# A change to a kernel

A Trainium2 kernel in Tile. Each change is traced through the code before it is run; then its result is given, and at the end why.

## The inputs

From the reference program:

~~~python
kernel_name = 'mk_adj_preln_d4_adj_256_d86bb6'
~~~

The reference program's inputs, by name, type and shape:

~~~text
x: float32 [128, 64, 256]
adj: float32 [64, 64]
L0_gnn_W1: float32 [512, 256]
L0_gnn_b1: float32 [512]
L0_gnn_g1: float32 [512]
L0_gnn_be1: float32 [512]
L0_gnn_W2: float32 [256, 512]
L0_gnn_b2: float32 [256]
L0_gnn_g2: float32 [256]
L0_gnn_be2: float32 [256]
L1_gnn_Wg0: float32 [256, 256]
L1_gnn_bg0: float32 [256]
L1_gnn_Wg1: float32 [256, 256]
L1_gnn_bg1: float32 [256]
L1_gnn_Wih: float32 [4, 1024, 256]
L1_gnn_Whh: float32 [4, 1024, 256]
L1_gnn_bih: float32 [4, 1024]
L1_gnn_bhh: float32 [4, 1024]
L2_gnn_Wqkv: float32 [256, 768]
L2_gnn_Wo: float32 [256, 256]
L3_gnn_W: float32 [256, 768]
~~~

## The kernel

This version passes the check below.

~~~python
from contextlib import ExitStack
import concourse.bass as bass
import concourse.tile as tile
from concourse import mybir
from concourse.masks import make_identity
from concourse._compat import with_exitstack
F32 = mybir.dt.float32
AF = mybir.ActivationFunctionType
OP = mybir.AluOpType
AX = mybir.AxisListType
P = 128
EPS = 1e-5
NEG = -1e30
@with_exitstack
def kernel_body(
    ctx: ExitStack,
    tc: tile.TileContext,
    x: bass.AP,
    adj: bass.AP,
    adj_t: bass.AP,
    w1t: bass.AP,
    w2t: bass.AP,
    bn1: bass.AP,
    bn2: bass.AP,
    wg0: bass.AP,
    wg1: bass.AP,
    bg0: bass.AP,
    bg1: bass.AP,
    wih_t: bass.AP,
    whh_t: bass.AP,
    bih: bass.AP,
    bhh: bass.AP,
    wqkv: bass.AP,
    wo: bass.AP,
    w3: bass.AP,
    out: bass.AP,
):
    nc = tc.nc
    B, T, D = x.shape
    H0 = w1t.shape[1]
    KD = D // P
    KH = H0 // P
    G = 4 * D
    KG = G // P
    SKIP = wih_t.shape[0]
    HEADS = 4
    HD = D // HEADS
    CH = 512
    NJ = CH // P
    NB = CH // T
    NCH = B * T // CH
    SUP = 2
    assert 2 * T == P and D == 2 * P and HD * 2 == P and NCH % SUP == 0
    xr = x.rearrange("b t d -> (b t) d").rearrange("(c j p) d -> c p j d", j=NJ, p=P)
    outr = out.rearrange("b t d -> (b t) d").rearrange("(c j p) d -> c p j d", j=NJ, p=P)
    const = ctx.enter_context(tc.tile_pool(name="const", bufs=1))
    res = ctx.enter_context(tc.tile_pool(name="res", bufs=1))
    psum = ctx.enter_context(tc.tile_pool(name="psum", bufs=8, space=bass.MemoryType.PSUM))
    small = ctx.enter_context(tc.tile_pool(name="small", bufs=4))
    def pool(name, bufs, side="left"):
        stack = ExitStack()
        return stack.enter_context(tc.tile_pool(name=name, bufs=bufs, side=side,
                                                reuse_waits="tile")), stack.close
    def bank(name):
        return psum.tile([P, CH], F32, tag="ps", name=name)
    ident = const.tile([P, P], F32, name="ident")
    make_identity(nc, ident)
    mhalf = const.tile([P, 8], F32, name="mhalf")
    nc.vector.memset(mhalf, -0.5)
    def rsqrt(dst, src, eps):
        nc.gpsimd.tensor_scalar(dst, src, eps, None, op0=OP.add)
        nc.gpsimd.tensor_tensor(dst, dst, mhalf[:, : dst.shape[1]], OP.pow)
    adj_bd = const.tile([P, P], F32, name="adj_bd")
    adjt_bd = const.tile([P, P], F32, name="adjt_bd")
    nc.vector.memset(adj_bd, 0.0)
    nc.vector.memset(adjt_bd, 0.0)
    ahat_t = const.tile([P, P], F32, name="ahat_t")
    mask2 = const.tile([P, T], F32, name="mask2")
    mask3 = const.tile([P, 2 * T], F32, name="mask3")
    bn1_sb = const.tile([P, 3, KH], F32, name="bn1_sb")
    bn2_sb = const.tile([P, 3, KD], F32, name="bn2_sb")
    def degrees(setup):
        an = setup.tile([P, P], F32, name="an")
        ant = setup.tile([P, P], F32, name="ant")
        nc.vector.tensor_add(an, adj_bd, ident)
        nc.vector.tensor_add(ant, adjt_bd, ident)
        deg = setup.tile([P, 4], F32, name="deg")
        dg = setup.tile([P, P], F32, name="dg")
        nc.vector.tensor_mul(dg, an, ident)
        nc.vector.tensor_reduce(deg[:, 0:1], ant, AX.X, OP.add)
        nc.vector.tensor_reduce(deg[:, 1:2], an, AX.X, OP.add)
        nc.vector.tensor_reduce(deg[:, 2:3], dg, AX.X, OP.add)
        nc.vector.tensor_add(deg[:, 3:4], deg[:, 0:1], deg[:, 1:2])
        nc.vector.tensor_sub(deg[:, 3:4], deg[:, 3:4], deg[:, 2:3])
        dinv = setup.tile([P, 1], F32, name="dinv")
        rsqrt(dinv, deg[:, 3:4], 0.0)
        return an, dinv
    def normalized(setup, an, dinv):
        rows = setup.tile([P, P], F32, name="rows")
        nc.vector.tensor_scalar(rows, an, dinv, None, op0=OP.mult)
        pt = bank("pt_ahat")
        nc.tensor.transpose(pt[:, :P], rows, ident)
        nc.vector.tensor_scalar(ahat_t, pt[:, :P], dinv, None, op0=OP.mult)
    def masks(setup):
        causal = setup.tile([P, P], F32, name="causal")
        nc.gpsimd.affine_select(
            out=causal, in_=adj_bd, pattern=[[-1, P]], compare_op=OP.is_ge, fill=NEG, base=0,
            channel_multiplier=1,
        )
        for e in range(2):
            r = slice(e * T, (e + 1) * T)
            nc.vector.tensor_copy(mask2[r, :], causal[r, r])
            for i in range(2):
                nc.vector.tensor_scalar(mask3[r, i * T : (i + 1) * T], adj_bd[r, r], 0.0, NEG,
                                        op0=OP.is_equal, op1=OP.mult)
    def keep_busy(n, name):
        ps = bank(f"idle_{name}")
        for i in range(n):
            nc.tensor.transpose(ps[:, :P], ident, ident)
    def ln_stats(src, name):
        st = small.tile([P, NJ, 6], F32, tag="ln_st", name=f"st_{name}")
        mv = small.tile([P, NJ, 2], F32, tag="ln_mv", name=f"mv_{name}")
        for j in range(NJ):
            nc.vector.bn_stats(st[:, j, :], src[:, j, :])
            nc.vector.bn_aggr(mv[:, j, :], st[:, j, :])
        rstd = small.tile([P, NJ], F32, tag="ln_rstd", name=f"rstd_{name}")
        rsqrt(rstd, mv[:, :, 1], EPS)
        return mv, rstd
    def ln_apply(dst, src, mv, rstd, name):
        nmr = small.tile([P, NJ], F32, tag="ln_nmr", name=f"nmr_{name}")
        nc.vector.scalar_tensor_tensor(nmr, mv[:, :, 0], -1.0, rstd, op0=OP.mult, op1=OP.mult)
        for j in range(NJ):
            nc.scalar.activation(dst[:, j, :], src[:, j, :], AF.Relu, bias=nmr[:, j : j + 1],
                                 scale=rstd[:, j : j + 1])
    def layernorm_relu(dst, src, name):
        ln_apply(dst, src, *ln_stats(src, name), name)
    def half(r):
        return slice(r * T, (r + 1) * T)
    def aggregate(src, mat, name):
        banks = [bank(f"agg{e}_{name}").rearrange("p (k j t) -> p k j t", j=NJ, t=T) for e in range(2)]
        for j in range(NJ):
            for k in range(KD):
                for i in range(2):
                    for e in range(2):
                        f = slice(k * P + i * T, k * P + (i + 1) * T)
                        nc.tensor.matmul(banks[e][half(i), k, j, :], src[half(e), j, f],
                                         mat[half(e), half(e)], start=True, stop=True)
        return [ps.rearrange("p k j t -> p (k j) t") for ps in banks]
    def to_channels(dst, src, name):
        for k in range(KD):
            ps = bank(f"tc{k}_{name}")
            pv = ps.rearrange("p (t e r n) -> p t r e n", t=NJ // 2, e=2, r=2)
            for j in range(NJ):
                nc.tensor.transpose(pv[:, j // 2, j % 2], src[:, j, k * P : (k + 1) * P], ident)
            if k % 2 == 0:
                nc.vector.tensor_copy(dst[:, k, :], ps)
            else:
                nc.scalar.copy(dst[:, k, :], ps)
    def to_tokens(src, name):
        banks = [bank(f"at{h}_{name}") for h in range(NJ // 2)]
        for j in range(NJ):
            for k in range(KD):
                f = j % 2 * D + k * P
                nc.tensor.transpose(banks[j // 2][:, f : f + P], src(k, j), ident)
        return banks
    Q = P // 32
    dram = ctx.enter_context(tc.tile_pool(name="dram", bufs=4, space=bass.MemoryType.DRAM))
    def put(mid, name):
        far = dram.tile([P, Q, CH * KD // Q], F32, tag="far", name=f"far_{name}")
        nc.sync.dma_start(far, mid)
        return far
    def get(dst, far):
        src = far.rearrange("(a t) b n -> b t a n", a=Q)
        for b in range(Q):
            nc.sync.dma_start(dst[b * 32 : (b + 1) * 32], src[b])
    def add_squares(dst, base, src):
        for h in range(2):
            q = slice(h * Q // 2, (h + 1) * Q // 2)
            def part(a):
                return a.rearrange("p j (k q c) -> p q (j k) c", k=KD, q=Q)[:, q]
            nc.vector.tensor_add(part(dst), part(base), src[:, q].rearrange("p q (n c) -> p q n c", c=32))
    def bn_params(stats, bn, pool, name):
        n = stats.shape[1]
        mv = pool.tile([P, n, 2], F32, name=f"mv_{name}")
        sc = pool.tile([P, n], F32, name=f"sc_{name}")
        sh = pool.tile([P, n], F32, name=f"sh_{name}")
        for m in range(n):
            one = slice(m, m + 1)
            nc.vector.bn_aggr(mv[:, m, :], stats[:, m, :, :].rearrange("p c s -> p (c s)"))
            rsqrt(sc[:, one], mv[:, m, 1:2], EPS)
            nc.vector.tensor_mul(sc[:, one], sc[:, one], bn[:, 1, one])
            nc.vector.tensor_mul(sh[:, one], mv[:, m, 0:1], sc[:, one])
            nc.vector.tensor_sub(sh[:, one], bn[:, 2, one], sh[:, one])
        return sc, sh
    st2 = const.tile([P, KD, NCH, 6], F32, name="st2")
    z2 = {}
    wqk_sb = const.tile([P, KD, D], F32, name="wqk_sb")
    wvo_sb = const.tile([P, KD, D], F32, name="wvo_sb")
    nc1 = const.tile([P, KD, P], F32, name="nc1")
    c2 = const.tile([P, D], F32, name="c2")
    z1b, close_z1b = pool("z1b", 1)
    w0, close_w0 = pool("w0", 1)
    l0, close_l0 = pool("l0", 2)
    setup, close_setup = pool("setup", 1, "right")
    w1_sb = w0.tile([P, KD, H0], F32, name="w1_sb")
    st1 = w0.tile([P, KH, NCH, 6], F32, name="st1")
    z1, hs, aggs = {}, {}, {}
    def load0(c):
        xt = l0.tile([P, NJ, D], F32, tag="xt", name=f"xt_{c}", bufs=3)
        nc.sync.dma_start(xt, xr[c])
        hs[c] = l0.tile([P, NJ, D], F32, tag="h", name=f"h_{c}")
        return xt
    def norm0(c):
        xt = load0(c)
        layernorm_relu(hs[c], xt, f"a{c}")
    def aggregate0(c):
        aggs[c] = l0.tile([P, KD, CH], F32, tag="agg", name=f"agg_{c}")
        dst = aggs[c].rearrange("p k (j e t) -> p e (k j) t", e=2, t=T)
        for e, ps in enumerate(aggregate(hs.pop(c), ahat_t, f"a{c}")):
            if e == 0:
                nc.vector.tensor_copy(dst[:, e], ps)
            else:
                nc.scalar.copy(dst[:, e], ps)
    def product1(c):
        agg = aggs.pop(c)
        lo = res.tile([P, KD, CH], F32, tag=f"r{c}", name=f"z1a_{c}")
        hi = z1b.tile([P, KH - KD, CH], F32, tag=f"z{c}", name=f"z1b_{c}")
        z1[c] = [lo[:, m, :] for m in range(KD)] + [hi[:, m, :] for m in range(KH - KD)]
        for m in range(KH):
            if c == 0 and 2 * m == KH:
                aggregate0(1)
                ln_apply(hs[2], *stats2, "a2")
            ps = bank(f"z1_{c}_{m}")
            for k in range(KD):
                nc.tensor.matmul(ps, w1_sb[:, k, m * P : (m + 1) * P], agg[:, k, :],
                                 start=(k == 0), stop=(k == KD - 1))
            nc.scalar.activation(z1[c][m], ps, AF.Identity, bias=bn1_sb[:, 0, m : m + 1])
            nc.vector.bn_stats(st1[:, m, c, :], z1[c][m])
        z2[c] = lo
    def product2(chunks, by_block):
        h1 = {c: l0b.tile([P, KH, CH], F32, tag="h1", name=f"h1_{c}") for c in chunks}
        banks = {(c, m): bank(f"z2_{c}_{m}") for c in chunks for m in range(KD)}
        for k in range(KH):
            for c in chunks:
                nc.scalar.activation(h1[c][:, k, :], z1[c][k], AF.Relu, bias=sh1[:, k : k + 1],
                                     scale=sc1[:, k : k + 1])
        order = [(c, m, k) for c in chunks for m in range(KD) for k in range(KH)]
        for c, m, k in sorted(order, key=lambda o: o[2]) if by_block else order:
            nc.tensor.matmul(banks[c, m], w2_sb[:, k, m * P : (m + 1) * P], h1[c][:, k, :],
                             start=(k == 0), stop=(k == KH - 1))
        for c in chunks:
            for m in range(KD):
                nc.vector.tensor_scalar(z2[c][:, m, :], banks[c, m], bn2_sb[:, 0, m : m + 1], None,
                                        op0=OP.add)
                nc.vector.bn_stats(st2[:, m, c, :], z2[c][:, m, :])
    with tc.manual_schedule(engines={mybir.EngineType.PE, mybir.EngineType.DVE,
                                     mybir.EngineType.Activation, mybir.EngineType.Pool,
                                     mybir.EngineType.SP}):
        for e in range(2):
            r = slice(e * T, (e + 1) * T)
            nc.sync.dma_start(adj_bd[r, r], adj)
            nc.scalar.dma_start(adjt_bd[r, r], adj_t)
        xts = [l0.tile([P, NJ, D], F32, tag="xt", name=f"xt_{c}", bufs=3) for c in range(2)]
        nc.sync.dma_start(xts[0][:, : NJ // 2], xr[0][:, : NJ // 2])
        nc.scalar.dma_start(xts[0][:, NJ // 2 :], xr[0][:, NJ // 2 :])
        nc.gpsimd.dma_start(w1_sb, w1t.rearrange("(k p) f -> p k f", p=P))
        nc.sync.dma_start(xts[1], xr[1])
        for c in range(2):
            hs[c] = l0.tile([P, NJ, D], F32, tag="h", name=f"h_{c}")
        nc.sync.dma_start(bn1_sb, bn1)
        an, dinv = degrees(setup)
        keep_busy(20, "a")
        mv, rstd = ln_stats(xts[0], "a0")
        normalized(setup, an, dinv)
        keep_busy(16, "b")
        ln_apply(hs[0], xts[0], mv, rstd, "a0")
        mv, rstd = ln_stats(xts[1], "a1")
        aggregate0(0)
        ln_apply(hs[1], xts[1], mv, rstd, "a1")
        keep_busy(8, "c")
        xt = load0(2)
        stats2 = xt, *ln_stats(xt, "a2")
        product1(0)
    tc.no_sync_barrier()
    with tc.manual_schedule(engines={mybir.EngineType.PE}):
        nc.gpsimd.dma_start(bn2_sb, bn2)
        masks(setup)
        close_setup()
        l0b, close_l0b = pool("l0b", 2, "right")
        w2_sb = l0b.tile([P, KH, D], F32, name="w2_sb", bufs=1)
        nc.gpsimd.dma_start(w2_sb, w2t.rearrange("(k p) f -> p k f", p=P))
        for c in range(1, NCH):
            if c + 1 < NCH:
                aggregate0(c + 1)
            if c + 2 < NCH:
                norm0(c + 2)
            product1(c)
        sc1, sh1 = bn_params(st1, bn1_sb, w0, "bn1")
        product2([0, 1], True)
        close_l0()
        stage, close_stage = pool("stage", 1)
        wqkv_sb = stage.tile([P, KD, 3 * D], F32, name="wqkv_sb")
        wo_sb = stage.tile([P, KD, D], F32, name="wo_sb")
        bg0_sb = stage.tile([P, D], F32, name="bg0_sb")
        bg1_sb = stage.tile([P, D], F32, name="bg1_sb")
        wg1_st = stage.tile([P, KD, D], F32, name="wg1_st")
        nc.sync.dma_start(wqkv_sb, wqkv.rearrange("(k p) f -> p k f", p=P))
        nc.sync.dma_start(wo_sb, wo.rearrange("(k p) f -> p k f", p=P))
        nc.sync.dma_start(bg0_sb, bg0.partition_broadcast(P))
        nc.sync.dma_start(bg1_sb, bg1.partition_broadcast(P))
        nc.sync.dma_start(wg1_st, wg1.rearrange("(k p) f -> p k f", p=P))
        wt = stage.tile([P, 3 * KD, D], F32, name="wt")
        c1 = stage.tile([P, KD, P], F32, name="c1")
        def weight_transposes():
            for f in range(3 * KD):
                ps = bank(f"wt_{f}")
                for k in range(KD):
                    nc.tensor.transpose(ps[:, k * P : (k + 1) * P],
                                        wqkv_sb[:, k, f * P : (f + 1) * P], ident)
                nc.vector.tensor_copy(wt[:, f, :], ps[:, :D])
        def weight_products():
            for m in range(KD):
                ps = bank(f"c1_{m}")
                nc.tensor.matmul(ps[:, :P], bg0_sb[:, m * P : (m + 1) * P], adjt_bd, start=True,
                                 stop=True)
                nc.scalar.copy(c1[:, m, :], ps[:, :P])
                nc.scalar.mul(nc1[:, m, :], ps[:, :P], -1.0)
            for a in range(KD):
                for dst, lhs, rhs in ((wqk_sb, 0, wt[:, KD : 2 * KD, :]), (wvo_sb, 2 * KD, wo_sb)):
                    ps = bank(f"wp_{a}_{lhs}")
                    for f in range(KD):
                        nc.tensor.matmul(ps[:, :D], wt[:, lhs + f, a * P : (a + 1) * P],
                                         rhs[:, f, :], start=(f == 0), stop=(f == KD - 1))
                    nc.scalar.copy(dst[:, a, :], ps[:, :D])
            ps = bank("c2")
            for k in range(KD):
                nc.tensor.matmul(ps[:, :D], c1[:, k, :], wg1_st[:, k, :], start=(k == 0),
                                 stop=(k == KD - 1))
            nc.vector.tensor_add(c2, ps[:, :D], bg1_sb)
        for c in range(2, NCH):
            product2([c], False)
        weight_transposes()
        sc2, sh2 = bn_params(st2, bn2_sb, const, "bn2")
        weight_products()
    close_stage()
    close_w0()
    close_z1b()
    close_l0b()
    xs = {}
    w1, close_w1 = pool("w1", 1)
    l1, close_l1 = pool("l1", 2)
    l1r, close_l1r = pool("l1r", 2, "right")
    wg0_sb = w1.tile([P, KD, D], F32, name="wg0_sb")
    wg1_sb = w1.tile([P, KD, D], F32, name="wg1_sb")
    nc.sync.dma_start(wg0_sb, wg0.rearrange("(k p) f -> p k f", p=P))
    nc.sync.dma_start(wg1_sb, wg1.rearrange("(k p) f -> p k f", p=P))
    bias = const.tile([P, SKIP, KG], F32, name="bias")
    bias2 = const.tile([P, SKIP, KG], F32, name="bias2")
    nc.sync.dma_start(bias, bih)
    nc.sync.dma_start(bias2, bhh)
    nc.vector.tensor_add(bias, bias, bias2)
    wih_sb, whh_sb = [], []
    for p in range(SKIP):
        wih_sb.append(w1.tile([P, KD, G], F32, name=f"wih_{p}"))
        whh_sb.append(w1.tile([P, KD, G], F32, name=f"whh_{p}") if p else None)
    def load_windows(p):
        nc.gpsimd.dma_start(wih_sb[p], wih_t[p].rearrange("(k p) f -> p k f", p=P))
        if p:
            nc.gpsimd.dma_start(whh_sb[p], whh_t[p].rearrange("(k p) f -> p k f", p=P))
    load_windows(0)
    load_windows(1)
    hTs = {}
    def convolutions(c):
        xt = l1.tile([P, NJ, D], F32, tag="xt", name=f"xt1_{c}", bufs=2)
        nc.sync.dma_start(xt, xr[c])
        y = l1r.tile([P, KD, CH], F32, tag="g", name=f"y_{c}", bufs=3)
        for m in range(KD):
            nc.vector.tensor_scalar(y[:, m, :], z2[c][:, m, :], sc2[:, m : m + 1],
                                    sh2[:, m : m + 1], op0=OP.mult, op1=OP.add)
        if c < SUP:
            banks = to_tokens(lambda k, j: y[:, k, j * P : (j + 1) * P], f"b{c}")
        else:
            mid = res.tile([P, Q, CH * KD // Q], F32, tag=f"r{c}", name=f"ym_{c}")
            for k in range(KD):
                nc.vector.transpose(
                    mid.rearrange("p b (j k c) -> p k j b c", j=NJ, k=KD)[:, k],
                    y[:, k, :].rearrange("p (j b t) -> p j b t", b=Q, t=32))
            far = put(mid, f"y{c}")
            dst = y.rearrange("p k (q n) -> p (k q) n", q=2)
            get(dst, far)
        yield
        xs[c] = res.tile([P, NJ, D], F32, tag=f"r{c}", name=f"xs_{c}")
        if c < SUP:
            for h, ps in enumerate(banks):
                t = slice(2 * h, 2 * h + 2)
                nc.vector.tensor_add(xs[c][:, t, :], xt[:, t, :],
                                     ps.rearrange("p (j d) -> p j d", d=D))
        else:
            add_squares(xs[c], xt, dst)
        stats = ln_stats(xs[c], f"b{c}")
        yield
        h = l1r.tile([P, NJ, D], F32, tag="g", name=f"h1_{c}", bufs=3)
        ln_apply(h, xs[c], *stats, f"b{c}")
        yield
        agg = l1r.tile([P, KD, CH], F32, tag="g", name=f"agg1_{c}", bufs=3)
        for e, ps in enumerate(aggregate(h, adjt_bd, f"b{c}")):
            nc.vector.tensor_copy(
                agg.rearrange("p k (j e t) -> p e (k j) t", e=2, t=T)[:, e], ps)
        yield
        v = l1r.tile([P, KD, CH], F32, tag="g", name=f"v1_{c}", bufs=3)
        for m in range(KD):
            ps = bank(f"v1_{c}_{m}")
            for k in range(KD):
                nc.tensor.matmul(ps, wg0_sb[:, k, m * P : (m + 1) * P], agg[:, k, :],
                                 start=(k == 0), stop=(k == KD - 1))
            nc.vector.tensor_tensor(v[:, m, :].rearrange("p (j n) -> p j n", n=P),
                                    ps.rearrange("p (j n) -> p j n", n=P),
                                    nc1[:, m, None, :].to_broadcast([P, NJ, P]), OP.max)
        yield
        u = l1r.tile([P, NJ, D], F32, tag="g", name=f"u1_{c}", bufs=3)
        for t in range(NJ // 2):
            ps = bank(f"u1_{c}_{t}").rearrange("p (j d) -> p j d", d=D)
            for i in range(2):
                j = 2 * t + i
                for k in range(KD):
                    nc.tensor.matmul(ps[:, i, :], v[:, k, j * P : (j + 1) * P], wg1_sb[:, k, :],
                                     start=(k == 0), stop=(k == KD - 1))
            nc.vector.tensor_add(u[:, 2 * t : 2 * t + 2, :], ps,
                                 c2[:, None, :].to_broadcast([P, 2, D]))
        yield
        hT = hTs[c // SUP][:, :, c % SUP * CH : (c % SUP + 1) * CH]
        for e, ps in enumerate(aggregate(u, adjt_bd, f"c{c}")):
            nc.scalar.activation(hT.rearrange("p k (n e) -> p e k n", e=2)[:, e],
                                 ps.rearrange("p (k j) t -> p k (j t)", k=KD), AF.Relu)
        yield
    def lstm(p, hT, nb, name):
        nw = T // p
        n = nb * nw
        hv = hT.rearrange("p k (j t e) -> p k j t e", t=T, e=2)
        wi, wh, bs = wih_sb[p - 1], whh_sb[p - 1], bias[:, p - 1, :]
        cell = [None] * KD
        hs = None
        for s in range(p):
            cols = slice(s, s + (nw - 1) * p + 1, p)
            last = s == p - 1
            hn = None if last else l1.tile([P, KD, CH], F32, tag="hs", name=f"hs_{name}_{s}")
            gates = (0, 1, 2, 3) if s else (0, 2, 3)
            done = []
            for c in range(KD):
                banks = {q: bank(f"g{q}_{name}_{s}_{c}") for q in gates}
                for q in gates:
                    o = slice((q * KD + c) * P, (q * KD + c + 1) * P)
                    for k in range(KD):
                        nc.tensor.matmul(
                            banks[q][:, :n].rearrange("p (j w e) -> p j w e", w=nw, e=2),
                            wi[:, k, o], hv[:, k, :, cols, :],
                            start=(k == 0), stop=(not s and k == KD - 1))
                for q in gates:
                    o = slice((q * KD + c) * P, (q * KD + c + 1) * P)
                    for k in range(KD if s else 0):
                        nc.tensor.matmul(banks[q][:, :n], wh[:, k, o], hs[:, k, :n],
                                         start=False, stop=(k == KD - 1))
                g = {}
                for q in gates:
                    t = l1.tile([P, CH], F32, tag=f"gate{q}", name=f"gate{q}_{name}_{s}_{c}")
                    g[q] = t[:, :n]
                    nc.scalar.activation(g[q], banks[q][:, :n], AF.Tanh if q == 2 else AF.Sigmoid,
                                         bias=bs[:, q * KD + c : q * KD + c + 1])
                if s:
                    nc.vector.tensor_mul(g[0], g[0], g[2])
                    nc.vector.tensor_mul(cell[c], cell[c], g[1])
                    nc.vector.tensor_add(cell[c], cell[c], g[0])
                else:
                    t = l1.tile([P, CH], F32, tag=f"cell{c}", name=f"cell{c}_{name}")
                    cell[c] = t[:, :n]
                    nc.vector.tensor_mul(cell[c], g[0], g[2])
                nc.scalar.activation(g[2], cell[c], AF.Tanh)
                done.append((g[3], g[2]))
                if not last:
                    nc.vector.tensor_mul(hn[:, c, :n], g[3], g[2])
                if not (last and c == KD - 1):
                    yield
            if last:
                for c, (o, t) in enumerate(done):
                    nc.vector.tensor_mul(hv[:, c, :, cols, :],
                                         o.rearrange("p (j w e) -> p j w e", w=nw, e=2),
                                         t.rearrange("p (j w e) -> p j w e", w=nw, e=2))
            hs = hn
        yield
    def residual(c, hT):
        i = c % SUP
        mid = l1r.tile([P, Q, CH * KD // Q], F32, tag="g", name=f"hm_{c}", bufs=3)
        for k in range(KD):
            for e in range(2):
                nc.vector.transpose(
                    mid.rearrange("p (e h) (j k c) -> p k e j h c", e=2, j=NJ, k=KD)[:, k, e],
                    hT[:, k, i * CH : (i + 1) * CH].rearrange("p (j h t e) -> p e j h t", e=2,
                                                              h=Q // 2, t=32)[:, e])
        far = put(mid, f"h{c}")
        yield
        dst = hT[:, i, :].rearrange("p (q n) -> p q n", q=Q)
        get(dst, far)
        yield
        add_squares(xs[c], xs[c], dst)
        yield
    def lstms(sc, hT):
        for p in range(1, SKIP + 1):
            per = NB * min(p, SUP)
            for i in range(SUP * NB // per):
                yield from lstm(p, hT[:, :, i * per * T : (i + 1) * per * T], per, f"{sc}_{p}_{i}")
    def new_hT(sc):
        hTs[sc] = l1r.tile([P, KD, SUP * CH], F32, tag="hT", name=f"hT_{sc}")
    st, steps = {}, {}
    def step(f):
        steps[f.__name__] = f
    def norm(c, l):
        st[c, "n" + l] = ln_stats(xs[c], f"n{l}_{c}")
    def apply(c, l, h):
        st[c, "h" + l] = h
        ln_apply(h, xs[c], *st.pop((c, "n" + l)), f"n{l}_{c}")
    def transposes(c, l, hT):
        st[c, "hT" + l] = hT
        to_channels(hT, st.pop((c, "h" + l)), f"n{l}_{c}")
    def early(c):
        norm(c, "2")
        yield
        apply(c, "2", l1r.tile([P, NJ, D], F32, tag="g", name=f"h2_{c}", bufs=3))
        yield
        if not c:
            new_hT(NCH // SUP)
        transposes(c, "2", hTs[NCH // SUP][:, :, c * CH : (c + 1) * CH])
        yield
    RESIDUAL = (0, 0, 0, 0, 3, 5)
    CONV = (1, 2, 3, 5, 7, 8), (7, 10, 11, 12, 13, 14, 15)
    AHEAD = 17
    FIRST = (0, 2, 4, 5, 6, 7, 8)
    EARLY = (1, 2, 7), (8, 9, 13)
    START = (0, 1, 0, 0, 1, 0, 1, 0, 1, 0, 1, 0, 1)
    with tc.manual_schedule(engines={mybir.EngineType.PE, mybir.EngineType.DVE, mybir.EngineType.Pool,
                                     mybir.EngineType.SP}):
        new_hT(0)
        convs = {c: convolutions(c) for c in range(NCH)}
        for n, i in enumerate(START):
            if n == 2:
                keep_busy(4, "d")
            if n == 5:
                keep_busy(30, "e")
            next(convs[i])
        load_windows(2)
        load_windows(3)
        last = NCH // SUP - 1
        for sc in range(last + 1):
            todo = {}
            def units(places, unit):
                for n in places:
                    todo.setdefault(n, []).append(unit)
            if sc:
                rs = [residual((sc - 1) * SUP + i, hTs[sc - 1]) for i in range(SUP)]
                for n, u in zip(RESIDUAL, rs * 3):
                    units([n], u)
            else:
                units([0], convs[1])
            if sc < last:
                units(CONV[0] if sc else FIRST, convs[(sc + 1) * SUP])
                units(CONV[1], convs[(sc + 1) * SUP + 1])
                new_hT(sc + 1)
            else:
                for i in range(SUP):
                    units(EARLY[i], early(i))
            if sc + 1 < last:
                units([AHEAD], convs[(sc + 2) * SUP])
            for n, _ in enumerate(lstms(sc, hTs[sc])):
                for u in todo.pop(n, ()):
                    next(u)
            assert not todo
    close_l1()
    close_w1()
    w2p, close_w2 = pool("w2", 1)
    l2, close_l2 = pool("l2", 2)
    w3_sb = w2p.tile([P, KD, 3 * D], F32, name="w3_sb")
    nc.sync.dma_start(w3_sb, w3.rearrange("(k p) f -> p k f", p=P))
    def project_v(dst, hT, w, first, name):
        for t in range(NJ // 2):
            ps = bank(f"v_{name}_{t}").rearrange("p (j d) -> p j d", d=D)
            for i in range(2):
                j = 2 * t + i
                for k in range(KD):
                    nc.tensor.matmul(ps[:, i, :], hT[:, k, j * P : (j + 1) * P],
                                     w[:, k, first : first + D], start=(k == 0),
                                     stop=(k == KD - 1))
            nc.scalar.copy(dst[:, 2 * t : 2 * t + 2, :], ps)
    def project_t(m, hT, w, name):
        ps = bank(f"p{m}_{name}")
        for k in range(KD):
            nc.tensor.matmul(ps, w[:, k, m * P : (m + 1) * P], hT[:, k, :],
                             start=(k == 0), stop=(k == KD - 1))
        return ps
    def shifted(s, n, name):
        mx = small.tile([P, n], F32, tag=f"mx{n}", name=f"mx_{name}")
        nc.vector.tensor_reduce(mx, s, AX.X, OP.max)
        nc.gpsimd.tensor_tensor(s, s, mx[:, :, None].to_broadcast([P, n, T]), OP.subtract)
    def sums(s, n, name):
        sm = small.tile([P, n], F32, tag=f"sm{n}", name=f"sm_{name}")
        nc.vector.tensor_reduce(sm, s, AX.X, OP.add)
        return sm
    def divided(s, sm, n, name):
        rs = small.tile([P, n], F32, tag=f"rs{n}", name=f"rs_{name}")
        nc.vector.reciprocal(rs, sm)
        nc.vector.tensor_mul(s, s, rs[:, :, None].to_broadcast([P, n, T]))
    def transposed(dst, src, n, name):
        for b in range(0, n, NJ):
            w = min(n - b, NJ)
            ps = bank(f"tr_{name}_{b}")
            for i in range(w):
                nc.tensor.transpose(
                    ps[:, i * P : (i + 1) * P],
                    src[:, 2 * (b + i) : 2 * (b + i) + 2, :].rearrange("p r t -> p (r t)"), ident)
            d = dst[:, b : b + w, :].rearrange("p j n -> p (j n)")
            if b == 0:
                nc.scalar.copy(d, ps[:, : w * P])
            else:
                nc.vector.tensor_copy(d, ps[:, : w * P])
    def columns(j, e):
        b = (j // 2 * 2 + e) * 2 + j % 2
        return slice(b * T, (b + 1) * T)
    def pairs(a, r):
        return a.rearrange("p (t r) d -> p r t d", r=2)[:, r]
    for l in "23":
        steps["norm" + l] = lambda c, l=l: norm(c, l)
        steps["apply" + l] = lambda c, l=l: apply(
            c, l, l2.tile([P, NJ, D], F32, tag="h", name=f"h{l}_{c}"))
        steps["chan" + l] = lambda c, l=l: transposes(
            c, l, l2.tile([P, KD, CH], F32, tag="hT", name=f"hT{l}_{c}"))
    @step
    def q2(c):
        st[c, "q2"] = q = l2.tile([P, KD, CH], F32, tag="q", name=f"q2_{c}")
        hT = st[c, "hT2"]
        nc.scalar.copy(q[:, 0, :], project_t(0, hT, wqk_sb, f"q2_{c}"))
        st[c, "q2b"] = project_t(1, hT, wqk_sb, f"q2_{c}")
    @step
    def copyq2(c):
        nc.vector.tensor_copy(st[c, "q2"][:, 1, :], st.pop((c, "q2b")))
    @step
    def v2(c):
        st[c, "v2"] = v = l2.tile([P, NJ, D], F32, tag="v", name=f"v2_{c}")
        project_v(v, st[c, "hT2"], wvo_sb, 0, f"2_{c}")
    @step
    def score2(c):
        q, hT = st.pop((c, "q2")), st.pop((c, "hT2"))
        ps = bank(f"s2_{c}")[:, : NJ * T].rearrange("p (j t) -> p j t", t=T)
        for j in range(NJ):
            for e in range(2):
                for k in range(KD):
                    nc.tensor.matmul(ps[half(e), j, :], q[:, k, columns(j, e)],
                                     hT[:, k, columns(j, e)], start=(k == 0), stop=(k == KD - 1))
        st[c, "s2"] = s = l2.tile([P, NJ, T], F32, tag="s2", name=f"s2_{c}")
        nc.vector.scalar_tensor_tensor(s, ps, float(D) ** -0.5,
                                       mask2[:, None, :].to_broadcast([P, NJ, T]),
                                       op0=OP.mult, op1=OP.add)
        shifted(s, NJ, f"2_{c}")
    @step
    def exp2(c):
        nc.scalar.activation(st[c, "s2"], st[c, "s2"], AF.Exp)
    @step
    def divide2(c):
        s = st[c, "s2"]
        divided(s, sums(s, NJ, f"2_{c}"), NJ, f"2_{c}")
    @step
    def turn2(c):
        st[c, "att2"] = att = l2.tile([P, NJ // 2, P], F32, tag="att2", name=f"att2_{c}")
        transposed(att, st.pop((c, "s2")), NJ // 2, f"2_{c}")
    @step
    def out2(c):
        att, v = st.pop((c, "att2")), st.pop((c, "v2"))
        ps = [bank(f"o2_{c}_{r}").rearrange("p (t d) -> p t d", d=D) for r in range(2)]
        for t in range(NJ // 2):
            for e in range(2):
                for r in range(2):
                    nc.tensor.matmul(ps[r][half(e), t, :], att[half(r), t, half(e)],
                                     v[half(r), 2 * t + e, :], start=True, stop=True)
        for r in range(2):
            nc.vector.tensor_add(pairs(xs[c], r), pairs(xs[c], r), ps[r])
    def qk3(c, m):
        if m == 0:
            st[c, "q3"] = l2.tile([P, KD, CH], F32, tag="q", name=f"q3_{c}")
            st[c, "k3"] = l2.tile([P, KD, CH], F32, tag="k", name=f"k3_{c}")
        hT = st[c, "hT3"]
        nc.scalar.copy(st[c, "q3"][:, m, :], project_t(m, hT, w3_sb, f"q3_{c}"))
        nc.vector.tensor_copy(st[c, "k3"][:, m, :], project_t(KD + m, hT, w3_sb, f"k3_{c}"))
    for m in range(KD):
        steps[f"qk{m}"] = lambda c, m=m: qk3(c, m)
    def scores(c):
        q, kk = st.pop((c, "q3")), st.pop((c, "k3"))
        st[c, "s3"] = s = l2.tile([P, NJ * HEADS, T], F32, tag="s3", name=f"s3_{c}")
        sv = s.rearrange("p (t m r j) k -> p r (t m) (j k)", m=KD, r=2, j=2)
        ps = [bank(f"s3_{c}_{r}").rearrange("p (t m j k) -> p t m j k", m=KD, j=2, k=T)
              for r in range(2)]
        for m in range(KD):
            for j in range(NJ):
                for e in range(2):
                    for r in range(2):
                        nc.tensor.matmul(ps[r][half(e), j // 2, m, j % 2, :],
                                         q[half(r), m, columns(j, e)],
                                         kk[half(r), m, columns(j, e)], start=True, stop=True)
        return s, sv, [p.rearrange("p t m j k -> p (t m) (j k)") for p in ps]
    def masked(sv, ps):
        nc.vector.scalar_tensor_tensor(sv, ps, float(HD) ** -0.5,
                                       mask3[:, None, :].to_broadcast([P, ps.shape[1], 2 * T]),
                                       op0=OP.mult, op1=OP.add)
    @step
    def score3(c):
        s, sv, ps = scores(c)
        for r in range(2):
            masked(sv[:, r], ps[r])
        shifted(s, NJ * HEADS, f"3_{c}")
    @step
    def v3(c):
        st[c, "v3"] = v = l2.tile([P, NJ, D], F32, tag="v", name=f"v3_{c}")
        project_v(v, st.pop((c, "hT3")), w3_sb, 2 * D, f"3_{c}")
    @step
    def exp3(c):
        nc.scalar.activation(st[c, "s3"], st[c, "s3"], AF.Exp)
    @step
    def sum3(c):
        st[c, "sm3"] = sums(st[c, "s3"], NJ * HEADS, f"3_{c}")
    @step
    def divide3(c):
        divided(st[c, "s3"], st.pop((c, "sm3")), NJ * HEADS, f"3_{c}")
    @step
    def turn3(c):
        st[c, "att3"] = att = l2.tile([P, NJ // 2 * HEADS, P], F32, tag="att3", name=f"att3_{c}")
        transposed(att, st.pop((c, "s3")), NJ // 2 * HEADS, f"3_{c}")
    def products3(ps, att, v, t):
        for hd in range(HEADS):
            f = slice(hd * HD, (hd + 1) * HD)
            for e in range(2):
                for r in range(2):
                    nc.tensor.matmul(ps[r][half(e), f], att[half(r), t * HEADS + hd, half(e)],
                                     v[half(r), 2 * t + e, f], start=True, stop=True)
    @step
    def out3(c):
        att, v = st.pop((c, "att3")), st.pop((c, "v3"))
        ps = [bank(f"o3_{c}_{r}").rearrange("p (t d) -> p t d", d=D) for r in range(2)]
        for t in range(NJ // 2):
            products3([p[:, t, :] for p in ps], att, v, t)
        st[c, "o3"] = ps
    @step
    def store(c):
        o = l2.tile([P, NJ, D], F32, tag="o", name=f"o_{c}")
        for r, ps in enumerate(st.pop((c, "o3"))):
            nc.vector.tensor_add(pairs(o, r), pairs(xs[c], r), ps)
        nc.sync.dma_start(outr[c], o)
    @step
    def table(c):
        nc.scalar.activation(small.tile([P, 1], F32, tag="table", name="table"),
                             hTs[last][:, 0, :1], AF.Exp)
    ends = {NCH - SUP + i: residual(NCH - SUP + i, hTs[NCH // SUP - 1]) for i in range(SUP)}
    steps["res1"] = lambda c: next(ends[c])
    def halves(f):
        steps[f.__name__ + "a"] = lambda c: f(c, 0)
        steps[f.__name__ + "b"] = lambda c: f(c, 1)
    N3 = NJ * HEADS // 2
    @step
    def score3h(c):
        st[c, "s3all"], sv, ps = scores(c)
        for t in range(2):
            for r in range(2):
                masked(sv[:, r, t * KD : (t + 1) * KD], ps[r][:, t * KD : (t + 1) * KD])
            shifted(st[c, "s3all"][:, t * N3 : (t + 1) * N3, :], N3, f"3{t}_{c}")
    @halves
    def exp3(c, t):
        s = st[c, "s3", t] = st[c, "s3all"][:, t * N3 : (t + 1) * N3, :]
        nc.scalar.activation(s, s, AF.Exp)
    @halves
    def sum3(c, t):
        st[c, "sm3", t] = sums(st[c, "s3", t], N3, f"3{t}_{c}")
    @halves
    def divide3(c, t):
        divided(st[c, "s3", t], st[c, "sm3", t], N3, f"3{t}_{c}")
    @halves
    def turn3(c, t):
        if not t:
            st[c, "att3"] = l2.tile([P, NJ // 2 * HEADS, P], F32, tag="att3", name=f"att3_{c}")
        ps = bank(f"tr_3{t}_{c}")
        for i in range(HEADS):
            nc.tensor.transpose(ps[:, i * P : (i + 1) * P],
                                st[c, "s3", t][:, 2 * i : 2 * i + 2, :].rearrange("p r t -> p (r t)"),
                                ident)
        d = st[c, "att3"][:, t * HEADS : (t + 1) * HEADS, :].rearrange("p j n -> p (j n)")
        if t:
            nc.vector.tensor_copy(d, ps)
        else:
            nc.scalar.copy(d, ps)
    @halves
    def out3(c, t):
        att, v = st[c, "att3"], st[c, "v3"]
        st[c, "o3", t] = [bank(f"o3_{c}_{t}_{r}")[:, :D] for r in range(2)]
        products3(st[c, "o3", t], att, v, t)
    @halves
    def store(c, t):
        if not t:
            st[c, "o"] = l2.tile([P, NJ, D], F32, tag="o", name=f"o_{c}")
        o = st[c, "o"]
        for r in range(2):
            nc.vector.tensor_add(o[:, 2 * t + r, :], xs[c][:, 2 * t + r, :], st[c, "o3", t][r])
        nc.sync.dma_start(outr[c][:, 2 * t : 2 * t + 2], o[:, 2 * t : 2 * t + 2])
    ROUND = """exp3-2 q2+0 sum3-2 apply3-1 divide3-2 copyq2+0 v2+0 norm2+1 score2+0 turn3-2 chan3-1 exp2+0
               out3-2 store-2 divide2+0 qk0-1 apply2+1 qk1-1 turn2+0 chan2+1 out2+0 score3-1 norm3+0 v3-1"""
    FIRST = """table+0 q2+0 norm2+2 copyq2+0 apply2+2 res1+14 res1+15 v2+0 score2+0 res1+14 res1+15
               exp2+0 q2+1 divide2+0 copyq2+1 chan2+2 turn2+0 v2+1 res1+14 res1+15 out2+0 score2+1
               norm3+0 exp2+1 q2+2 divide2+1 copyq2+2 apply3+0 v2+2 norm2+3 turn2+1 score2+2 chan3+0
               out2+1 exp2+2 qk0+0 divide2+2 turn2+2 norm3+1 qk1+0 apply3+1 out2+2 score3+0 apply2+3
               chan3+1 chan2+3 exp3+0 v3+0 sum3+0 divide3+0 norm3+2 qk0+1 turn3+0 qk1+1 out3+0 store+0
               score3+1 v3+1"""
    LAST = """q2+0 copyq2+0 exp3-2 sum3-2 v2+0 apply3-1 divide3-2 score2+0 v3-2 exp2+0 divide2+0
              turn3-2 turn2+0 chan3-1 out2+0 out3-2 norm3+0 store-2 qk0-1 apply3+0 qk1-1 chan3+0
              score3-1 qk0+0 exp3-1 sum3-1 divide3-1 qk1+0 score3h+0 v3-1 exp3a+0 exp3b+0 sum3a+0
              turn3-1 out3-1 divide3a+0 sum3b+0 divide3b+0 store-1 v3+0 turn3a+0 turn3b+0 out3a+0
              storea+0 out3b+0 storeb+0"""
    assert (NCH, SUP) == (16, 2)
    def run(order, c):
        for name in order.split():
            i = max(name.find("+"), name.find("-"))
            steps[name[:i]](c + int(name[i:]))
    with tc.manual_schedule(engines={mybir.EngineType.PE, mybir.EngineType.DVE,
                                     mybir.EngineType.Activation, mybir.EngineType.Pool}):
        run(FIRST, 0)
        for c in range(3, NCH - 2):
            run(ROUND, c)
        run(ROUND.removesuffix("v3-1"), NCH - 2)
        run(LAST, NCH - 1)
    close_l2()
    close_w2()
    close_l1r()
def kernel(**inputs):
    import numpy as np
    import concourse.bacc as bacc
    from concourse.bass_utils import run_bass_kernel_spmd
    a = {k: np.asarray(v) for k, v in inputs.items()}
    def columns(*vectors):
        return np.stack([v.reshape(-1, P) for v in vectors]).transpose(2, 0, 1)
    device = {
        "x": a["x"],
        "adj": a["adj"],
        "adj_t": a["adj"].T,
        "w1t": a["L0_gnn_W1"].T,
        "w2t": a["L0_gnn_W2"].T,
        "bn1": columns(a["L0_gnn_b1"], a["L0_gnn_g1"], a["L0_gnn_be1"]),
        "bn2": columns(a["L0_gnn_b2"], a["L0_gnn_g2"], a["L0_gnn_be2"]),
        "wg0": a["L1_gnn_Wg0"],
        "wg1": a["L1_gnn_Wg1"],
        "bg0": a["L1_gnn_bg0"],
        "bg1": a["L1_gnn_bg1"],
        "wih_t": a["L1_gnn_Wih"].transpose(0, 2, 1),
        "whh_t": a["L1_gnn_Whh"].transpose(0, 2, 1),
        "bih": columns(*a["L1_gnn_bih"]),
        "bhh": columns(*a["L1_gnn_bhh"]),
        "wqkv": a["L2_gnn_Wqkv"],
        "wo": a["L2_gnn_Wo"],
        "w3": a["L3_gnn_W"],
    }
    nc = bacc.Bacc("TRN2", target_bir_lowering=False, num_devices=1)
    arrays, args = {}, []
    for name, v in device.items():
        v = np.ascontiguousarray(v)
        arrays[f"in_{name}_dram"] = v
        args.append(nc.dram_tensor(f"in_{name}_dram", v.shape, mybir.dt.from_np(v.dtype),
                                   kind="ExternalInput").ap())
    args.append(nc.dram_tensor("out_dram", a["x"].shape, F32, kind="ExternalOutput").ap())
    with tile.TileContext(nc) as tc:
        kernel_body(tc, *args)
    r = run_bass_kernel_spmd(nc, [arrays], core_ids=[0])
    return r.results[0]["out_dram"]
~~~

## The check

Each version is built for the chip and then run in the instruction-level simulator with its race detector on. The run must end, and the outputs must be finite and agree with the reference within bounds. A version can fail by a data race, a semaphore race, a deadlock, NaN or inf, wrong values, a read of memory that it has not written, or a refusal by the build. The simulator fills memory that was never written with NaN and refuses most reads of bytes that still belong to an earlier tile. Tile gives a tile its slot at its first write; tiles of one tag take their slots in the order in which the code first writes them, while other ready work may be reordered; a deadlock over slots is found when the kernel is built.

## Change 1, to the kernel above

~~~diff
--- before.py
+++ after.py
@@ -146,8 +146,8 @@
                         nc.tensor.matmul(banks[e][half(i), k, j, :], src[half(e), j, f],
                                          mat[half(e), half(e)], start=True, stop=True)
         return [ps.rearrange("p k j t -> p (k j) t") for ps in banks]
-    def to_channels(dst, src, name):
-        for k in range(KD):
+    def to_channels(dst, src, name, blocks=range(KD)):
+        for k in blocks:
             ps = bank(f"tc{k}_{name}")
             pv = ps.rearrange("p (t e r n) -> p t r e n", t=NJ // 2, e=2, r=2)
             for j in range(NJ):
@@ -338,8 +338,9 @@
                                  stop=(k == KD - 1))
             nc.vector.tensor_add(c2, ps[:, :D], bg1_sb)
         for c in range(2, NCH):
+            if c == NCH - 2:
+                weight_transposes()
             product2([c], False)
-        weight_transposes()
         sc2, sh2 = bn_params(st2, bn2_sb, const, "bn2")
         weight_products()
     close_stage()
@@ -397,6 +398,7 @@
                                      ps.rearrange("p (j d) -> p j d", d=D))
         else:
             add_squares(xs[c], xt, dst)
+        yield
         stats = ln_stats(xs[c], f"b{c}")
         yield
         h = l1r.tile([P, NJ, D], F32, tag="g", name=f"h1_{c}", bufs=3)
@@ -404,8 +406,11 @@
         yield
         agg = l1r.tile([P, KD, CH], F32, tag="g", name=f"agg1_{c}", bufs=3)
         for e, ps in enumerate(aggregate(h, adjt_bd, f"b{c}")):
-            nc.vector.tensor_copy(
-                agg.rearrange("p k (j e t) -> p e (k j) t", e=2, t=T)[:, e], ps)
+            d = agg.rearrange("p k (j e t) -> p e (k j) t", e=2, t=T)[:, e]
+            if c < SUP and e:
+                nc.scalar.copy(d, ps)
+            else:
+                nc.vector.tensor_copy(d, ps)
         yield
         v = l1r.tile([P, KD, CH], F32, tag="g", name=f"v1_{c}", bufs=3)
         for m in range(KD):
@@ -518,9 +523,9 @@
     def apply(c, l, h):
         st[c, "h" + l] = h
         ln_apply(h, xs[c], *st.pop((c, "n" + l)), f"n{l}_{c}")
-    def transposes(c, l, hT):
+    def transposes(c, l, hT, blocks=range(KD)):
         st[c, "hT" + l] = hT
-        to_channels(hT, st.pop((c, "h" + l)), f"n{l}_{c}")
+        to_channels(hT, st[c, "h" + l], f"n{l}_{c}", blocks)
     def early(c):
         norm(c, "2")
         yield
@@ -528,23 +533,24 @@
         yield
         if not c:
             new_hT(NCH // SUP)
-        transposes(c, "2", hTs[NCH // SUP][:, :, c * CH : (c + 1) * CH])
-        yield
+        for k in range(KD):
+            transposes(c, "2", hTs[NCH // SUP][:, :, c * CH : (c + 1) * CH], [k])
+            yield
     RESIDUAL = (0, 0, 0, 0, 3, 5)
-    CONV = (1, 2, 3, 5, 7, 8), (7, 10, 11, 12, 13, 14, 15)
+    CONV = (1, 1, 2, 3, 5, 7, 8), (7, 10, 10, 11, 12, 13, 14, 15)
     AHEAD = 17
-    FIRST = (0, 2, 4, 5, 6, 7, 8)
-    EARLY = (1, 2, 7), (8, 9, 13)
-    START = (0, 1, 0, 0, 1, 0, 1, 0, 1, 0, 1, 0, 1)
+    FIRST = (0, 2, 2, 4, 5, 6, 7, 8)
+    EARLY = (1, 2, 7, 7), (8, 9, 13, 13)
+    START = (0, 1, 0, 0, 1, 0, 1, 0, 1, 0, 1, 0, 1, 0, 1)
     with tc.manual_schedule(engines={mybir.EngineType.PE, mybir.EngineType.DVE, mybir.EngineType.Pool,
                                      mybir.EngineType.SP}):
         new_hT(0)
         convs = {c: convolutions(c) for c in range(NCH)}
         for n, i in enumerate(START):
-            if n == 2:
-                keep_busy(4, "d")
-            if n == 5:
-                keep_busy(30, "e")
+            if n == 7:
+                keep_busy(30, "d")
+            if n == 8:
+                keep_busy(6, "e")
             next(convs[i])
         load_windows(2)
         load_windows(3)
~~~

### Trace

1. Hunks in order.
- `to_channels` gains `blocks=range(KD)`: touches `ps` banks and `dst[:, k, :]`.
- `weight_transposes()` moves to before `product2([14])`: six `wt_{f}` banks of tag `ps`; reads `wqkv_sb`, writes `wt`.
- `convolutions` gains a `yield` between the add and `ln_stats`.
- The layer-1 aggregate copy goes to ScalarE for `c < SUP and e`: bank agg1 and tile `agg` (tag `g`).
- `transposes` gains `blocks` and no longer pops `h`.
- `early` yields once per block.
- `CONV`, `FIRST`, `EARLY` and `START` change.
- `keep_busy` calls move to n == 7 (30 transposes) and n == 8 (6).

2. `to_channels` by blocks. With D = 256, KD = 2. The layer-2 and layer-3 callers take the default `range(2)`, so their code is unchanged. `early` passes `[0]`, then `[1]`. Block 0 fills bank `tc0` and is copied by VectorE to `dst[:, 0, :]`; block 1 fills `tc1` and is copied by ScalarE to `dst[:, 1, :]`. Both halves are written before `q2+0` reads `hT2`.

3. Is `st[c, "h2"]` wrong or held too long without the pop? The second call needs the key, so a pop would have raised an error; `st[c, "h" + l]` reads it. Each (c, l) key is set once by `apply` before its transposes. Does a reference left in a dictionary keep a slot? `hTs` keeps all nine `hT` tiles in a tag with `bufs=2`, and `z2[c]` keeps the tile of tag `r{c}` while `mid` takes its single slot. Release therefore follows accessors, and the last accessor of `h2` is still the block-1 transposes.

4. Moved `weight_transposes`. For c = 2..13 only `product2` runs; at c = 14 the six f trips come first, then `product2([14])`, `product2([15])`. `wqkv_sb` is written by `nc.sync.dma_start(wqkv_sb, ...)`, issued in the code before the loop. That DMA waits for the l0 tiles on its own bytes, and the last readers of all l0 tiles, `ln_apply`, `aggregate0` and `product1`, are earlier. Nothing it waits for sits behind the transposes, so the in-order PE queue stalls at most for the DMA.

5. Can the banks lock in that section? Each `wt_{f}` bank is written by two transposes, read by one `tensor_copy`, then freed. PE alone is manual, so first writes follow code order: z2_13 banks, wt_0..wt_5, z2_14_0, z2_14_1. The z2_13 banks are read by VectorE operations that depend only on their matmuls. Eight slots suffice, since every earlier bank is freed without a later one. `h1` for c = 14 needs the slot of chunk 12, whose matmuls precede. `wt` is complete before `weight_products` reads it, and its room in `stage` already existed.

6. Generator counts. `convolutions` yields now: load/y, add, stats, h, agg, v, u, hT = 8.
- `START`: zeros at 0,2,3,5,7,9,11,13 = 8; ones at 1,4,6,8,10,12,14 = 7, plus `units([0], convs[1])` = 8.
- convs[2]: `FIRST` has 8 places.
- Odd chunks: `CONV[1]` has 8.
- Even chunks from 4: one `AHEAD` and seven in `CONV[0]` = 8. For sc = 6, `sc + 1 < last` is false, but convs[14] was advanced at sc = 5; it gets its seven at sc = 6.
- `early`: norm, apply, two blocks = 4, with four places each.

The eighth `next` stops at the last `yield`, so no StopIteration arises.

7. Does `assert not todo` hold? The loaded window weights are 0..3, and the largest place is 17. With NB = 8, p = 1 gives 2 trips of 2 yields, p = 2 gives 4, p = 3 gives 6, p = 4 gives 8: 22 in all, n = 0..21 for SKIP = 4. Every place is reached.

8. Order inside the super-chunks. Old `CONV[0]` did add+stats at 1, h at 2, agg at 3, v at 5, u at 7, hT at 8. New: add 1, stats 1, then 2, 3, 5, 7, 8. No other unit is at 1 ahead of or between the pair except `early`, which exists only where no conv does. `CONV[1]` with 10,10 and `FIRST` with 2,2 collapse likewise, as does 7,7 and 13,13. Tag `g` sees the same sequence there.

9. START by hand, tag `g` with 3 slots. n0 y0, n1 y1 (both last read by `to_tokens`); n2 add0; n3 stats0; n4 add1; n5 h0; n6 stats1; n7 agg0 (h0, agg0 live); n8 h1 (agg0, h1); n9 v0 (agg0, h1, v0); n10 agg1 (h1, v0, agg1); n11 u0 (v0, agg1, u0); n12 v1 (agg1, u0, v1); n13 hT0 frees u0; n14 u1 (v1, u1). The peak is three, and each new tile needs only a slot whose last reader comes earlier. `xs[0]` exists at n2, before stats0 at n3. `ln_*` tags hold at most two statistics of their four.

10. Is half 1 of `hTs[0]` read before it is written? `lstm(1)` for i = 0 spans columns 0..511 and yields n = 0 and n = 1. convs[1]'s eighth part runs after n = 0; i = 1 starts after n = 1. The order is right.

11. Banks around START. `at` banks of chunks 0 and 1 take four. They are read at n2 and n4 by VectorE, before any bank at n7. `idle_d` makes five, the aggregate pair seven, `idle_e` eight. Idle banks have no reader and are freed when their transposes end. Names `idle_d` and `idle_e` stay unique against a, b, c. `ident` is in `const`, written at the start.

12. New ScalarE copy. Source: bank e = 1, PSUM fp32; destination: SBUF fp32. The Trainium skill's PSUM page lets ScalarE read PSUM. Could it collide with the VectorE copy? VectorE reads bank e = 0 and `aggregate` allocates two separate banks, so the bank × quadrant collision of that page does not arise. Writes into `agg` are disjoint: e picks columns j*128 + e*64 onward. `(k j)` merges, since the k stride 512 equals 4*128. The matmul of `v1` reads `agg[:, k, :]` and Tile makes it wait for both writers.

13. ScalarE is not manual in that block. Can its copy be stuck? It needs the PE aggregate of the same chunk and the `g` slot of `agg`, which step 9 counts. ScalarE work that may run earlier, such as h1, needs stats1 and a `g` slot, free by step 9. PE waits for ScalarE at v0, but ScalarE waits for nothing behind v0. No cycle is seen.

14. Weighing. The counts match, the values are unchanged arithmetic, and slot use stays within bounds. The riskiest new access is the ScalarE write of half of `agg`; it is closed by the separate banks from `bank(f"agg{e}_{name}")` and by the disjoint `[:, e]` views. The next riskiest is the early `weight_transposes`, closed by the DMA into `wqkv_sb` issued before the loop. The forecast is a pass.

Verdict before the run: it passes the check (chance of passing: 93 in 100).

### Result

The version passed the check. It also gave the right result on a Trainium2 chip.

## Why change 1 passed

A near version deadlocked:

~~~text
DeadlockException: Deadlock detected!
Tile hT_8_8530 (needed by I-8542, InstTensorCopy from kernel.py::158) is waiting for a slot of tag 'hT' of pool 'l1r' (bufs=2); all of that tag's slots are held by hT_6_6658, hT_7_7541.
If the tiles on a line above must be live at the same time, raise bufs= for their tag or give some of them another tag.
  line 876, in kernel: with tile.TileContext(nc) as tc:
~~~

From that version to this one:

~~~diff
--- before.py
+++ after.py
@@ -541,5 +541,5 @@
     AHEAD = 17
     FIRST = (0, 2, 2, 4, 5, 6, 7, 8)
-    EARLY = (1, 2, 3, 3), (4, 5, 7, 13)
+    EARLY = (1, 2, 7, 7), (8, 9, 13, 13)
     START = (0, 1, 0, 0, 1, 0, 1, 0, 1, 0, 1, 0, 1, 0, 1)
     with tc.manual_schedule(engines={mybir.EngineType.PE, mybir.EngineType.DVE, mybir.EngineType.Pool,
~~~

The easiest place to break is the slot of `hT_8`. Tag `hT` has two buffers, and in the last super-chunk `hT_7` is in use by the LSTM. `hT_6` stays live for the residuals of chunks 12 and 13: `RESIDUAL = (0, 0, 0, 0, 3, 5)` with `rs * 3` puts their third steps, `add_squares(xs[c], xs[c], dst)`, at places 3 and 5, and `dst` is a view of `hT_6`.

`EARLY = (1, 2, 7, 7), (8, 9, 13, 13)` makes the first block, and so the first write of `hT_8`, come at place 7, after both reads.

The near version had `(1, 2, 3, 3)`. There the block-0 `nc.vector.tensor_copy(dst[:, k, :], ps)` was placed at 3, ahead of chunk 13's `add_squares` at 5 on VectorE, whose order is manual. The copy waited for a slot that only the later add could free. The message names the `InstTensorCopy` of line 158, the ScalarE copy of block 1 into the same tile, tag `hT` and the holders `hT_6_6658` and `hT_7_7541`. It does not name the last reader; from the code it is likely the add at place 5. The rule comes from the code's order and the message.

The trace in hindsight. The forecast was right, but no step tested the slot that decides the case. Step 3 noted `hT` with `bufs=2` only to argue that references do not hold slots; step 8 compared tag `g`; step 9 counted tag `g` in START. Step 14's "slot use stays within bounds" had no count for `hT` behind it, and it ranked the ScalarE write of `agg` as riskiest. The recounts agree: 8 yields per convolution, 22 LSTM yields, peak of three `g` tiles. The result settles the doubts about the moved transposes and the ScalarE copy, on the chip as well.

To carry over. When a change moves or splits steps in a hand-ordered schedule, find for each tile's first write the last reader of the tile whose slot it takes, and, where both are on the same in-order engine, check that this reader comes earlier.
